# A change to a kernel

A Trainium2 kernel in Tile. Each change is traced through the code before it is run; then its result is given, and at the end why.

## The inputs

From the reference program:

~~~python
kernel_name = 'mk_gnn_preln_d1_gnn_r8_1a4c0d'
_drawn_inputs = setup_inputs
def setup_inputs(seed: int=0):
    np.random.seed(seed)
    _w = jnp.asarray
    def _rec_inputs():
        import jax
        import jax.numpy as jnp
        _gk = jax.random.key(seed)
        x = -0.0005121 + 1.001 * jax.random.normal(jax.random.fold_in(_gk, 1), (6250, 64), jnp.float32)
        _s = jax.random.randint(jax.random.fold_in(_gk, 2), (100000,), 0, 6250, jnp.int32)
        _d = jax.random.randint(jax.random.fold_in(_gk, 3), (100000,), 0, 6250, jnp.int32)
        _loop = jnp.arange(6250, dtype=jnp.int32)
        src = jnp.concatenate([_s, _d, _loop])
        dst = jnp.concatenate([_d, _s, _loop])
        _o = jnp.argsort(dst, stable=True)
        src = src[_o]
        dst = dst[_o]
        edge_attr_64 = -8.16379e-05 + 0.999858 * jax.random.normal(jax.random.fold_in(_gk, 12), (206250, 64), jnp.float32)
        return (x, src, dst, edge_attr_64)
    x, src, dst, edge_attr_64 = _rec_inputs()
    def _L0_gnn_setup():
        import jax, jax.numpy as jnp
        import numpy as np
        N_NODES = 6250
        N_EDGES = 200000
        HID = 64
        key = jax.random.key(seed)
        ks = jax.random.split(key, 8)
        node_feat = jax.random.normal(ks[0], (N_NODES, HID), dtype=jnp.float32)
        edge_feat = jax.random.normal(ks[1], (N_EDGES, HID), dtype=jnp.float32)
        src = jax.random.randint(ks[2], (N_EDGES,), 0, N_NODES, dtype=jnp.int32)
        dst = jax.random.randint(ks[3], (N_EDGES,), 0, N_NODES, dtype=jnp.int32)
        s1 = 1.0 / np.sqrt(HID)
        s2 = 1.0 / np.sqrt(2 * HID)
        W1 = jax.random.uniform(ks[4], (HID, 2 * HID), jnp.float32, -s1, s1)
        b1 = jax.random.uniform(ks[5], (2 * HID,), jnp.float32, -s1, s1)
        W2 = jax.random.uniform(ks[6], (2 * HID, HID), jnp.float32, -s2, s2)
        b2 = jax.random.uniform(ks[7], (HID,), jnp.float32, -s2, s2)
        return {'node_feat': node_feat, 'edge_feat': edge_feat, 'src': src, 'dst': dst, 'W1': W1, 'b1': b1, 'W2': W2, 'b2': b2}
    _L0_gnn_all = _L0_gnn_setup()
    _L0_gnn_in = {k: v for k, v in _L0_gnn_all.items() if k in ('W1', 'b1', 'W2', 'b2')}
    del _L0_gnn_all
    return {'x': x, 'src': src, 'dst': dst, 'edge_attr_64': edge_attr_64, 'L0_gnn_W1': _L0_gnn_in['W1'], 'L0_gnn_b1': _L0_gnn_in['b1'], 'L0_gnn_W2': _L0_gnn_in['W2'], 'L0_gnn_b2': _L0_gnn_in['b2']}
def setup_inputs(seed=0):
    import zlib
    import numpy as np
    out = dict(_drawn_inputs(seed))
    spreads = {}
    factors = {'L0_gnn_b1': 7.07, 'L0_gnn_b2': 3.761}
    for name, (base, spread) in spreads.items():
        noise = np.random.default_rng([zlib.crc32(name.encode()), seed]).standard_normal(out[name].shape)
        drawn = base * np.exp(spread * noise) if base else spread * noise
        out[name] = jnp.asarray(drawn.astype(out[name].dtype))
    for name, factor in factors.items():
        out[name] = (out[name] * factor).astype(out[name].dtype)
    return out
~~~

## The kernel

This version passes the check below. Parts that the changes do not touch are left out, as marked.

~~~python
import struct
from contextlib import ExitStack
import concourse.bass as bass
import concourse.tile as tile
from concourse import mybir
from concourse.bass import ds
from concourse.masks import make_identity
from concourse._compat import with_exitstack
F32 = mybir.dt.float32
BF16 = mybir.dt.bfloat16
I32 = mybir.dt.int32
I16 = mybir.dt.int16
U8 = mybir.dt.uint8
F8 = mybir.dt.float8e5
F32R = mybir.dt.float32r
AF = mybir.ActivationFunctionType
OP = mybir.AluOpType
AX = mybir.AxisListType
PSUM = bass.MemoryType.PSUM
P = 128
N = 6250
E = 206250
D = 64
HID = 128
EPS = 1e-5
NP = 126
J = 8
G = -(-E // (P * J))
GN = 256
GB = 2
W = 42
CN = 42
JQ = 4
JP = 3
CT = JQ * JP
CE = CT * P
CQ = JP * P
QS = (0, 9, 20, 24)
WQ = 18
QP = 32
assert WQ <= QP and JQ * QP == 128 and QS[-1] + WQ == CN
WR = 64
WR_BITS = 6
ACOLS = N + W + WR
GP = 20
GA = G - GP
EA = GA * P * J
JL = 4
assert (E - (G - 1) * P * J) <= P * JL and J % JL == 0
HI = 49
LO_BITS = 7
DST_BITS = 13
V = 3
SLOTS = 127
NX = 14
BT = 84
BN = V * BT
NW = 23
SB = 3
ST = 6
STEPS = BT // ST
FRESH = 8
SC = ST * V
TURNS = (13, 8, 3)
# ... lines 65 to 76 stand in the diff
TAKE = 0
PLACE = 3
GROUPS = (1, 3)
LAST_GROUPS = (1, 5)
LAYERS = {11: 2, 5: 2}
BY_VECTOR = 24
BTL = 56
PAIR = 2 * ST
WPC = 64
TILES = (NW - 1) * BT + BTL
NWIN = TILES - NX
NS = NWIN * V
IC = -(-NWIN // P)
PC = -(-IC // 2)
FAR = 16383
NC = NS // CN
CV = CN // V
assert NC * CN == NS and BN % CN == 0 and CV * V == CN and NX == CV
RC = P // JQ
NT = -(-NC // RC)
L1 = 256
NR = GN * P * J // L1 // P
Q1 = 64
QA = Q1 + P
assert Q1 % 32 == 0 and Q1 + 96 <= GA < QA
DUMP = N + 2
A8 = 8
WS = 4
WL = 2
WE = 4
MARK = 0x4300
DIGIT_BITS = 0x4200
ONE = 0x3c
TOP = 0x60
HOTS = 3
ROWS = 2
EB = 36
HT = 18
R = 7 * EB
assert EB % HT == 0 and HT % ST == 0 and 32 * WS == P and 32 * WL >= HI and STEPS % 2 == 0 and FRESH % 2 == 0
HEAD_US = 1.7
STEP_US = 1.04
GATHER_US = 1.3
WORDS_US = 1.7
LAND_US = 4.0
NEED_P = N - 31 * GP - 6
OPENING_US = 8.0
QUIET_GATHERS = 7
def four_bytes(byte):
    return struct.unpack("<f", bytes([byte] * 4))[0]
@with_exitstack
def gnn_kernel(ctx: ExitStack, tc: tile.TileContext, x, src_t, dst_t, dst_g, edge, w1, b1, w2, b2, out):
    nc = tc.nc
    start = [b * BN - (NX * V if b > SB else 0) for b in range(NW)] + [NS]
    while start[-1] < N:
        start.append(min(start[-1] + BN, N))
# ... lines 133 to 139 left out
    def block_of(n):
        b = min(n // STEPS, NW - 1)
        return b, n - b * STEPS
    consts = ctx.enter_context(tc.tile_pool(name="consts", bufs=1))
    dram = ctx.enter_context(tc.tile_pool(name="dram", bufs=1, space=bass.MemoryType.DRAM))
    ps = ctx.enter_context(tc.tile_pool(name="ps", bufs=2, space=PSUM))
    work = ctx.enter_context(tc.tile_pool(name="work", bufs=2))
# ... lines 147 to 152 left out
    kq = consts.tile([P, 2, R, 2, 2], BF16, name="kq")
    kv = consts.tile([P, R, 2, 2], BF16, name="kv")
    hotb = consts.tile([P, HOTS, HT, (WS + WL) * A8], I32, name="hotb")
    late = ctx.enter_context(tc.tile_pool(name="late", bufs=1))
# ... lines 157 to 162 left out
    src = pr.tile([P, GA * J], I32, name="src")
# ... lines 164 to 167 left out
    firstp_i = pr.tile([1, GP + GA % 2], I32, name="firstp_i")
    nc.scalar.dma_start(firstp_i.rearrange("o (q h k) -> o q h k", h=2, k=1),
                        dst_g[GA // 2:G // 2, :, 0:1].unsqueeze(0))
# ... lines 171 to 173 left out
    def load_x(k, queue):
        h0, h1 = thirds[k]
        h1 = min(h1, HI - 1)
        queue.dma_start(xl[:, h0:h1, :], x[h0 * P:h1 * P, :].rearrange("(h l) d -> l h d", l=P))
# ... lines 178 to 182 left out
    starts = small.tile([1, NT * RC], F32, name="starts")
    nc.vector.memset(starts, 0.0)
    ones = consts.tile([P, P], F32, name="ones")
    nc.vector.memset(ones, 1.0)
# ... lines 187 to 220 left out
    for k, of in enumerate((1.0 - W, 0.5, WQ - 0.5)):
        nc.gpsimd.memset(edge_w[:, k:k + 1], of)
    needed = small.tile([1, GP], F32, name="needed")
    nc.gpsimd.iota(needed, pattern=[[31, GP]], base=NEED_P, channel_multiplier=0,
                   allow_small_or_imprecise_dtypes=True)
# ... lines 226 to 229 left out
    row_n = pr.tile([1, RC, JQ], F32, name="row_n")
    for q in range(JQ):
        nc.gpsimd.iota(row_n[:, :, q], pattern=[[CN, RC]], base=QS[q], channel_multiplier=0,
# ... lines 233 to 263 left out
    pf = ps.tile([P, IC], F32, tag="po", name="pf", bufs=1)
# ... lines 265 to 267 left out
    bank = ps.tile([P, 512], F32, name="bank", bufs=1)
# ... lines 269 to 275 left out
    nhalf = small.tile([P, IC], F32, name="nhalf")
    nc.vector.tensor_scalar(nhalf, nfirst, -1.0, 0.5, op0=OP.mult, op1=OP.add)
    inside = small.tile([P, PC + 1], F32, name="inside")
    nc.vector.memset(inside, 0.0)
    begins = small.tile([P, NC], F32, name="begins")
    nc.vector.tensor_scalar(begins_i, begins_i, P - 1, None, op0=OP.bitwise_and)
    nc.vector.tensor_scalar(begins, begins_i, 0, None, op0=OP.is_equal)
    identb = consts.tile([P, P], BF16, name="identb")
    nc.vector.tensor_copy(identb, ident)
    def gather(rows, source, index, op=OP.bypass):
        nc.gpsimd.indirect_dma_start(out=rows, out_offset=None, in_=source,
                                     in_offset=bass.IndirectOffsetOnAxis(ap=index, axis=0), compute_op=op)
    limit = small.tile([P, IC], F32, name="limit")
    nc.gpsimd.memset(limit[:, :4], float(Q1 * P * J))
    nc.gpsimd.memset(limit[:, 4:], float(EA))
    first = small.tile([P, IC, 2], F32, name="first")
    first_i = small.tile([P, IC], I32, name="first_i")
    rows_of = {}
    def fetch_row(i):
        at = rows_at + i * L1 if i < 11 else squares_at + (i - 11) * L1
        rows_of[i] = agg[:, at:at + L1].bitcast(I32)
        gather(rows_of[i], dst_g.rearrange("q h (r k) -> (q h r) k", k=L1), row_i[:, i:i + 1])
    def seek(i0, n):
        for i in range(i0, i0 + n):
            nc.scalar.activation(agg[:, junk_at:junk_at + L1 // 2].bitcast(BF16), rows_of[i], AF.Sign,
                                 bias=nhalf[:, i:i + 1], accum_out=first[:, i, 1:2])
    def place(i0, n):
        to = first[:, i0:i0 + n, 0]
        nc.vector.scalar_tensor_tensor(to, first[:, i0:i0 + n, 1], -0.5, middle[:, i0:i0 + n],
                                       op0=OP.mult, op1=OP.add)
        nc.vector.tensor_tensor(first_i[:, i0:i0 + n], to, limit[:, i0:i0 + n], op=OP.min)
    rel = consts.tile([P, NT * RC, JQ, JP], BF16, name="rel")
    dst_p = consts.tile([P, GP, J], I32, name="dst_p")
    rel_p = dst_p.bitcast(F32)
    base_i = consts.tile([1, GP], I32, name="base_i")
    row2 = small.tile([P, GP], F32, name="row2")
    starts_i = small.tile([1, NC], I32, name="starts_i")
    cols = small.tile([P, NT + 1], F32, name="cols")
    cols_i = small.tile([P, NT], I32, name="cols_i")
    known = {}
    def chunk_starts(c0, c1, tag="po", bufs=1):
        px = ps.tile([P, GN], F32, tag=tag, name="pstart", bufs=bufs)
        for i in range(IC):
            a, z = max(-(-i * P // CV), c0), min(-(-(i + 1) * P // CV), c1)
            if a < z:
                nc.tensor.matmul(px[:1, a - c0:z - c0], first[:, i, 0:1], begins[:, a:z], start=True, stop=True)
        known["s", c0] = px
    def chunk_rows(c0, c1):
        px = known.pop(("s", c0))
        s = starts[:, c0:c1]
        nc.vector.tensor_scalar(s, px[:1, :c1 - c0], float(G * P * J - CE), None, op0=OP.min)
        nc.vector.tensor_copy(starts_i[:, c0:c1], s)
    def chunk_quarters(t0, t1):
        n = (t1 - t0) * RC
        assert n <= JP * RC
        quarters = late.tile([P, JP * RC, JQ], F32, tag="dstq", bufs=2, name="quarters")[0:1, :n]
        nc.vector.tensor_tensor(quarters, starts[:, t0 * RC:t1 * RC].unsqueeze(2).to_broadcast([1, n, JQ]),
                                row_e.unsqueeze(1).to_broadcast([1, n, JQ]), op=OP.add)
        known["q", t0] = quarters
    def chunk_columns(t0, t1, tag="po", bufs=1):
        px = ps.tile([P, NT + 1], F32, tag=tag, name="pcols", bufs=bufs)
        quarters = known.pop(("q", t0))
        rows = [(t, quarters[:, (t - t0) * RC:(t - t0 + 1) * RC, :]) for t in range(t0, t1)]
        if t0 == 0:
            rows.append((NT, row_n))
        for t, of in rows:
            nc.tensor.matmul(px[:, t:t + 1], of.rearrange("o c q -> o (c q)"), ones[0:1, 0:1], start=True, stop=True)
        known["t", t0] = px
    def chunk_index(t0, t1):
        px = known.pop(("t", t0))
        nc.vector.tensor_copy(cols_i[:, t0:t1], px[:, t0:t1])
        nc.vector.tensor_scalar(cols[:, t0:t1], px[:, t0:t1], -float(CN), float(CN * EA), op0=OP.mult, op1=OP.add)
        if t0 == 0:
            nc.vector.tensor_copy(cols[:, NT:], px[:, NT:])
    pvs = {}
    dsts = {}
    def fetch_dst(t):
        dsts[t] = late.tile([P, CQ], I32, tag="dstq", bufs=2, name="dstq")
        gather(dsts[t], dst_g.rearrange("q h (k o) -> (q h k) o", o=1), cols_i[:, t:t + 1])
    def chunk_nodes(t):
        dst = dsts.pop(t)
        relq = dst.bitcast(F32)
        nc.vector.tensor_scalar(relq, dst, cols[:, NT:], float(CN * RC * t), op0=OP.subtract, op1=OP.subtract)
        nc.vector.scalar_tensor_tensor(relq, iota_q, cols[:, t:t + 1], relq, op0=OP.subtract, op1=OP.max)
        known["n", t] = relq
    def chunk_turn(t):
        relq = known.pop(("n", t)).rearrange("r (p k) -> r k p", k=JP)
        pt = ps.tile([P, JP, P], F32, tag="po", name="pdst", bufs=1)
        for k in range(JP):
            nc.tensor.transpose(pt[:, k, :], relq[:, k, :], ident)
        nc.scalar.activation(rel[:, t * RC:(t + 1) * RC].rearrange("p c q k -> p (c q) k"),
                             pt.rearrange("p k r -> p r k"), AF.Copy)
    feats = {}
    bases = {}
    units = []
    for b in range(NW):
        c0 = start[b] // CN
        c1 = c0 + nodes(b) // CN
        units += [(b, c, min(c1 - c, GB), i) for i, c in enumerate(range(c0, c1, GB))]
    assert sum(unit[2] for unit in units) == NC
    of_block = [[u for u, unit in enumerate(units) if unit[0] == b] for b in range(NW)]
    first_edges = {}
    def load_chunk(u, k):
        if u >= len(units):
            return
        _, c, n, _ = units[u]
        if k == 0:
            first_edges[u] = nc.values_load_multi_w_load_instructions(
                starts_i[0:1, c:c + n], engines=[mybir.EngineType.SP], min_val=0, max_val=G * P * J - CE,
                skip_runtime_bounds_check_because="sums of edges before, at most that by a min")[1]
            feats[u] = {}
        if k < n:
            feats[u][k] = work.tile([P, CT, D], F32, name="feat", bufs=FEATS)
            nc.sync.dma_start(feats[u][k].rearrange("p (q k) d -> p q (k d)", q=JQ),
                              edge[ds(first_edges[u][k], CE), :].rearrange("(q p k) d -> p q (k d)", p=P, k=JP))
    def load(u):
        for k in range(GB):
            load_chunk(u, k)
    hot_of = {}
    by_node = {}
    def chunk_hot(u):
        _, c, n, _ = units[u]
        hot_of[u] = work.tile([P, GB, CT, WQ], F32, tag="hotf", name="hotf")
        nc.vector.tensor_tensor(hot_of[u][:, :n].rearrange("p c j w -> p (c j) w"),
                                rel[:, c:c + n].rearrange("p c q k -> p (c q k)").unsqueeze(2)
                                .to_broadcast([P, n * CT, WQ]),
                                iota[:, :WQ].unsqueeze(1).to_broadcast([P, n * CT, WQ]), op=OP.is_equal)
    def chunk_sum(u, c):
        _, _, n, i = units[u]
        at = (i * GB + c) * D
# ... lines 406 to 412 left out
    def take_sums(b):
# ... lines 414 to 438 left out
    def add_sums():
        for g, pa in to_add:
            done_at[g] = max(made)
            to = agg[:, ds(bases.pop(g), W)]
# ... lines 443 to 445 left out
    def group_hot(g):
        n = tiles_of(g)
        hot_g[g] = spare["hotp"][g % GB]
        nc.vector.tensor_tensor(hot_g[g][:, :n], rel_p[:, g - GA, :n].unsqueeze(2).to_broadcast([P, n, W]),
                                iota[:, :W].unsqueeze(1).to_broadcast([P, n, W]), op=OP.is_equal)
    def sum_group(g, tiles):
        b = g % GB
        pa = bank[:, 512 - GB * W:].rearrange("p (b w) -> p b w", b=GB)[:, b, :]
        hot = hot_g.pop(g)
# ... lines 455 to 460 left out
        to_add.append((g, sum_p))
    def read_bases(g, n):
        got = nc.values_load_multi_w_load_instructions(
            base_i[0:1, g - GA:g - GA + n], engines=[mybir.EngineType.DVE], min_val=0, max_val=N - 1,
# ... lines 465 to 481 left out
    def norm_var(k):
        h0, h1 = thirds[k]
        nc.vector.tensor_reduce(var[:, h0:h1], squares.pop(k), AX.X, OP.add)
# ... lines 485 to 493 left out
    def norm_h(k):
        h0, h1 = thirds[k]
        nc.vector.scalar_tensor_tensor(xh[:, h0:h1], xh[:, h0:h1], 0.0, wide(rs, h0, h1), op0=OP.max, op1=OP.mult)
        nc.sync.dma_start(table.rearrange("(l h) d -> l h d", l=P)[:, h0:h1, :], xh[:, h0:h1])
# ... lines 498 to 500 left out
        at = squares_at + 4 * L1 + h0 * D
# ... lines 502 to 505 left out
    def split_lower(k):
        h0, h1 = thirds[k]
        nc.vector.tensor_tensor(h2[:, h0:h1, D:], xh[:, h0:h1], uppers.pop(k), op=OP.subtract)
# ... lines 509 to 517 left out
    parts = [(0, Q1), (Q1, GA)]
    srcf = src.bitcast(F32)
    pts = {}
    def src_turn(k):
        a, z = parts[k]
        nc.scalar.activation(srcf[:, a * J:z * J], src[:, a * J:z * J], AF.Copy)
        pts[k] = ps.tile([P, J, P], F32, tag="pc", name="psrc")
# ... lines 525 to 539 left out
    nc.sync.dma_start(src[:, Q1 * J:], src_t[:, Q1 * J:GA * J])
# ... lines 541 to 546 left out
    nc.vector.tensor_copy(firstp, firstp_i[:, GA % 2:])
    pe = ps.tile([P, GP], F32, tag="po", name="pe", bufs=1)
    nc.tensor.matmul(pe, ones[0:1, :], firstp, start=True, stop=True)
    seek(0, 2)
    norm_var(0)
    place(0, 2)
    norm_center(2)
    norm_var(1)
    seek(2, 2)
# ... lines 556 to 558 left out
    seek(4, 3)
# ... lines 560 to 570 left out
    nc.sync.dma_start(src_p, src_t[:, GA * J:])
    nc.sync.dma_start(dst_p, dst_t.rearrange("p (g j) -> p g j", j=J)[:, GA:, :])
    for e in range(J // JL):
        part, of = slice(e * P * JL // J, (e + 1) * P * JL // J), slice((G - 1) * J + e * JL, (G - 1) * J + (e + 1) * JL)
        nc.sync.dma_start(src_p[part, (GP - 1) * J:(GP - 1) * J + JL], src_t[:P * JL // J, of])
        nc.sync.dma_start(dst_p[part, GP - 1, :JL], dst_t[:P * JL // J, of])
# ... lines 577 to 585 left out
    def fetch_words(i0, n, p, index):
        words_of[i0] = late.tile([P, 2, P], I32, name="words", bufs=2)
        for i in range(n):
            gather(words_of[i0][:p, i, :], packed_1[:, :] if i0 < 4 else packed[:, :], index[i])
    def fetch_pair(i0):
        n = min(2, IC - i0)
        fetch_words(i0, n, P, [first_i[:, i:i + 1] for i in range(i0, i0 + n)])
    unpacked = {}
    def unpack(i0, n, p, base, checked):
        words = words_of.pop(i0)[:p, :n]
        code = late.tile([P, 3, 2, 2, P], I16, name="code")
# ... lines 597 to 627 left out
    def turn_keys(i, p):
        code = unpacked[i]
        pk = ps.tile([P, 512], F32, tag="pv", name="pk").rearrange("s (q i k) -> s q i k", q=2, k=2)
# ... lines 631 to 634 left out
    def turn_values(i, p):
        code = unpacked.pop(i)
        pw = ps.tile([P, 512], F32, tag="po", name="pw", bufs=1)[:, :2 * P].rearrange("s (i k) -> s i k", k=2)
# ... lines 638 to 640 left out
    def in_ring(cols):
        for a, z, col in cols:
            while a < z:
                n = min(z - a, R - col % R)
                yield a, n, col % R
                a, col = a + n, col + n
    def key_copies(i, q, cols):
        pk = turned["k", i] if q == 0 else turned.pop(("k", i))
        for a, n, at in in_ring(cols):
# ... lines 650 to 653 left out
    def value_powers(i, cols):
        pw = turned.pop(("v", i))
        for a, n, at in in_ring(cols):
# ... lines 657 to 669 left out
    SX = (SB + 1) * BT - NX
    def columns(i):
        a, z = i * P, min(i * P + P, NWIN)
        mid = min(max(SX, a), z)
        return [(u - a, v - a, u + o) for u, v, o in ((a, mid, 0), (mid, z, NX)) if u < v]
    second_n = consts.tile([1, NX], I32, name="second_n")
    second_b = small.tile([NX, 1], F32, name="second_b")
    flags = {}
    def second_ends():
        ends = small.tile([P, IC + 1], F32, name="ends")
        nc.vector.memset(ends[:, IC:], float(EA))
        nc.vector.tensor_scalar(ends[:, :IC], first[:, :, 0], float(EA), None, op0=OP.min)
        pn = ps.tile([P, IC], F32, tag="po", name="pnext", bufs=1)
        nc.tensor.matmul(pn, shift[:, P:], ends[:, :IC], start=True, stop=False)
        nc.tensor.matmul(pn, shift[:, :P], ends[:, 1:], start=False, stop=True)
        flags["ends"], flags["next"] = ends, pn
    def second_flags():
        ends, pn = flags["ends"], flags.pop("next")
        flag = small.tile([P, IC], BF16, name="flag")
        nc.vector.scalar_tensor_tensor(flag, pn, -float(SLOTS), ends[:, :IC], op0=OP.add, op1=OP.is_gt)
        flags["flag"] = flag
    def second_ranks():
        flag = flags["flag"]
        prk = ps.tile([P, IC], F32, tag="po", name="prk", bufs=1)
        nc.tensor.matmul(prk, below, flag, start=True, stop=False)
        for i in range(IC - 1):
            nc.tensor.matmul(prk[:, i + 1:], onesb, flag[:, i:i + 1].to_broadcast([P, IC - 1 - i]),
                             start=False, stop=(i == IC - 2))
        flags["rank"] = prk
    def second_picks():
        flag, ends, prk = flags["flag"], flags["ends"], flags.pop("rank")
        fl = small.tile([P, 4, IC], F32, name="fl")
        rank, one = fl[:, 0, :], fl[:, 1, :]
        of = fl[:, 2:4, :].rearrange("p a i -> p i a")
        nc.vector.tensor_scalar(of[:, :, 0], nfirst, float(V), None, op0=OP.add)
        nc.vector.tensor_scalar(of[:, :, 1], ends[:, :IC], float(SLOTS), float(EA), op0=OP.add, op1=OP.min)
        nc.vector.tensor_scalar(one, nfirst, float(DUMP), None, op0=OP.subtract)
        nc.vector.scalar_tensor_tensor(rank, prk, 1.0, flag, op0=OP.add, op1=OP.mult)
        pick = late.tile([P, IC, NX], F32, tag="part", name="pick")
        nc.vector.tensor_tensor(pick, rank.unsqueeze(2).to_broadcast([P, IC, NX]),
                                iota[:, 1:NX + 1].unsqueeze(1).to_broadcast([P, IC, NX]), op=OP.is_equal)
        flags["pick"], flags["of"], flags["one"] = pick, of, one
    def second_words():
        pick, of, one = flags["pick"], flags["of"], flags["one"]
        pxn = ps.tile([P, 2 + NX], F32, tag="po", name="pxn", bufs=1)
        px, pn = pxn[:, :2], pxn[:, 2:]
        for i in range(IC):
            nc.tensor.matmul(px[:NX, :], pick[:, i, :], of[:, i, :], start=(i == 0), stop=(i == IC - 1))
        for i in range(IC):
            nc.tensor.matmul(pn[:1, :], one[:, i:i + 1], pick[:, i, :], start=(i == 0), stop=(i == IC - 1))
        flags["found"] = px, pn
    def second_found():
        px, pn = flags.pop("found")
        second_i = small.tile([NX, 1], I32, name="second_i")
        nc.vector.tensor_copy(second_i, px[:NX, 1:2])
        nc.vector.tensor_scalar(second_b, px[:NX, 0:1], float(V), None, op0=OP.subtract)
        nc.vector.tensor_scalar(second_n, pn[:1, :], float(DUMP), float(DUMP), op0=OP.add, op1=OP.min)
        flags["i"] = second_i
    def second_fetch():
        queue.insert(0, (WORDS_US / 2, lambda: fetch_words(2 * PC, 1, NX, [flags.pop("i")[:, :]])))
    RP = 4
    bad = small.tile([P, 2 + 2 * RP], F32, name="bad")
    sums_of = small.tile([P, 3], F32, name="sums_of")
    found = small.tile([1, 5], F32, name="found")
    def outside(k):
        over = ps.tile([P, 512], F32, tag="po", name="over", bufs=1)[:, :GP * J]
        nc.scalar.activation(over, rel_p.rearrange("p g j -> p (g j)"), AF.Relu, scale=1.0 if k else -1.0,
                             bias=edge_w[:, 0:1] if k else 0.0, accum_out=bad[:, k:k + 1])
    def inside_rel(n):
        part, k = divmod(n, 2)
        m = NC * CT // RP
        a = rel[:, :NC].rearrange("p c q k -> p (c q k)")[:, part * m:(part + 1) * m]
        over = ps.tile([P, 512], F32, tag="po", name="over", bufs=1)[:, :m]
        nc.scalar.activation(over, a, AF.Sign, scale=-1.0 if k else 1.0, bias=edge_w[:, 1 + k:2 + k],
                             accum_out=bad[:, 2 + n:3 + n])
    def limits():
        nc.vector.tensor_reduce(sums_of[:, 0:1], bad[:, :2], AX.X, OP.add)
        nc.vector.tensor_reduce(sums_of[:, 1:2], inside, AX.X, OP.add)
        nc.vector.tensor_reduce(sums_of[:, 2:3], bad[:, 2:], AX.X, OP.add)
        nc.vector.tensor_tensor(needed, row2[0:1, :], needed, op=OP.is_lt)
        nc.vector.tensor_reduce(found[:, 3:4], needed, AX.X, OP.max)
        pb = ps.tile([P, 3], F32, tag="po", name="pb", bufs=1)
        nc.tensor.matmul(pb, ones, sums_of, start=True, stop=True)
        known["b"] = pb
    odd_i = small.tile([1, 1], I32, name="odd_i")
    def limits_found():
        pb = known.pop("b")
        nc.vector.tensor_scalar(found[:, 0:1], pb[:1, 0:1], 0.0, None, op0=OP.is_gt)
        nc.vector.tensor_scalar(found[:, 1:2], pb[:1, 1:2], float(EA), None, op0=OP.not_equal)
        nc.vector.tensor_scalar(found[:, 2:3], pb[:1, 2:3], 2.0 * EA, None, op0=OP.not_equal)
        nc.vector.tensor_reduce(found[:, 4:5], found[:, :4], AX.X, OP.add)
        nc.vector.tensor_copy(odd_i, found[:, 4:5])
    made = [0, 0]
    NSTEP = -(-TILES // PAIR) * 2
    codes = {}
    hots = {}
    AHEAD = 2
    def encode(k):
        c, n = k * EB % R, min(EB, TILES - k * EB)
        at = work.tile([P, EB, 2, A8], BF16, name="at", bufs=1)
        of = work.tile([P, EB, 2, WE], BF16, name="of", bufs=1)
        for to, iota_k, m, key in ((at, iota_a, A8, kq[:, 0]), (of, iota_w, WE, kq[:, 1])):
            nc.vector.tensor_tensor(
                to[:, :n].rearrange("s i k (m o) -> s (i k) m o", o=2),
                iota_k.rearrange("s (m o) -> s m o", o=2).unsqueeze(1).to_broadcast([P, 2 * n, m // 2, 2]),
                key[:, c:c + n].rearrange("s i k o -> s (i k) o").unsqueeze(2).to_broadcast([P, 2 * n, m // 2, 2]),
                op=OP.is_equal)
        pairs_of = of[:, :n].rearrange("s i k (m o) -> s (i k) m o", o=2)
        nc.vector.tensor_tensor(pairs_of, pairs_of, kv[:, c:c + n].rearrange("s i k o -> s (i k) o").unsqueeze(2)
                                .to_broadcast([P, 2 * n, WE // 2, 2]), op=OP.mult)
        codes[k] = at, of
    def rows_of_tiles(j):
        if j * HT >= TILES:
            return
        at, of = codes[j * HT // EB]
        o, n = j * HT % EB, min(HT, TILES - j * HT)
        hot = hotb[:, j % HOTS]
        for k, c, m in ((0, 0, WS), (1, WS * A8, WL)):
            nc.vector.tensor_tensor(
                hot[:SLOTS, :n, c:c + m * A8].rearrange("s i (w a) -> s i w a", a=A8),
                at[:SLOTS, o:o + n, k].unsqueeze(2).to_broadcast([SLOTS, n, m, A8]),
                of[:SLOTS, o:o + n, k, :m].unsqueeze(3).to_broadcast([SLOTS, n, m, A8]), op=OP.mult)
        hots[j] = hot.bitcast(F8)
    def count(n):
        t0 = (n - 1) * ST
        m = min(PAIR, TILES - t0)
        pc = ps.tile([P, 1024], F32, tag="pc", name="pc")
        for j in range(m):
            hot = hots[(t0 + j) // HT][:, (t0 + j) % HT]
            nc.tensor.matmul(pc[:, j * WPC:j * WPC + HI], hot[:, :P], hot[:, P:P + HI], start=True, stop=True)
        b, s = block_of(n - 1)
        own = HI - (BY_VECTOR if n == NSTEP - 1 else 0)
        of = pc.bitcast(U8).rearrange("p (m h k) -> p h m k", h=WPC, k=4)
        for u, v, c in ring_runs(b, s * SC, s * SC + m * V):
            to = ring[:, :, c:c + v - u].rearrange("p h (m k) -> p h m k", k=V)
            u, v = u // V - s * ST, v // V - s * ST
            cuts = [0, PART[3], own] if s == STEPS - 2 else [0, own]
            for h0, h1 in zip(cuts, cuts[1:]):
                nc.scalar.activation(to[:, h0:h1], of[:, h0:h1, u:v, :V], AF.Copy)
            if own < HI:
                nc.vector.tensor_copy(to[:, own:], of[:, own:HI, u:v, :V])
    def products(b, a, z):
        if a == 0:
            pvs[b] = ps.tile([P, 512], F32, tag="pv", name="pv")[:, :columns_of_block(b)]
# ... lines 814 to 816 left out
    after = consts.tile([P, HI * D], F32, tag="x", name="after")
    XB = 4
    spare = {}
    at = [0]
# ... lines 821 to 830 left out
    tail = cut(NX * V)
    hids.append(spare["by_node"][:, :BN])
    hots_p = [cut(J * W) for _ in range(GB)]
    hids.append(hots_p[0][:, :BN])
    spare["hotp"] = [a.rearrange("p (j w) -> p j w", j=J) for a in hots_p]
    SECONDS = [(SB + 1) * STEPS + FRESH + 1 + 4 * k for k in range(-(-NX // 2))]
    def add_products(b):
        pv = pvs.pop(b)
# ... lines 839 to 845 left out
        if b == SB:
            for a, z, c in at_columns(b, n, n + NX * V):
                nc.vector.tensor_copy(tail[:, a - n:z - n], pv[:, c:c + z - a])
    def add_seconds(k):
        n = min(2, NX - k)
        node = nc.values_load_multi_w_load_instructions(
            second_n[0:1, k:k + n], engines=[mybir.EngineType.DVE], min_val=0, max_val=DUMP,
            skip_runtime_bounds_check_because="sums of a node's number and 0, at most DUMP by a min")[1]
# ... lines 854 to 857 left out
        b0, b1, slot = kept[g]
        assert all(b in stored for k in range(g) if kept[k][2] == slot for b in range(*kept[k][:2]))
# ... lines 860 to 870 left out
        b0, b1, slot = kept[g]
# ... lines 872 to 878 left out
    def mlp_hidden(b, k=0):
        n = start[b + 1] - start[b]
        made[b >= NW] = start[b + 1]
        ph = ps.tile([P, BN], F32, tag="pc" if k else "po", name="ph", bufs=2 if k else 1)
# ... lines 883 to 885 left out
    def mlp_product(b, k=0):
        hid = outs[b]
        po = ps.tile([P, 2, D], F32, tag="pc" if k else "po", name="po", bufs=2 if k else 1)
        for k in range(2):
            nc.tensor.matmul(po[:pairs[b], k, :], hid[:, k:2 * pairs[b]:2], w2s, start=True, stop=True)
        outs[b] = po
    def mlp_add(b):
        assert b in biased
        y = xs_of[b][:pairs[b]]
        nc.vector.tensor_tensor(y, outs.pop(b)[:pairs[b]], y, op=OP.add)
    def mlp_store(b):
        stored.add(b)
        nc.sync.dma_start(out[start[b]:start[b + 1], :].rearrange("(p k) d -> p k d", k=2), xs_of[b][:pairs[b]])
    parts_of = {}
    rows_of_h = {}
    def load_h(g):
        parts_of[g] = work.tile([P, J, D], F32, name="pfeat", bufs=ROWS)
        n = tiles_of(g)
        rows = edge[g * P * J:g * P * J + P * n, :].rearrange("(p e j) d -> e p (j d)", e=J // n, j=n)
        for e in range(J // n):
            nc.sync.dma_start(parts_of[g][e * P * n // J:(e + 1) * P * n // J, :n].rearrange("p j d -> p (j d)"),
                              rows[e])
    queue = []
    pool = [0.0]
    def fetch_h(g):
        if g >= G:
            return
        rows_of_h[g] = work.tile([P, J, D], F32, name="hrows", bufs=ROWS)
        for j in range(tiles_of(g)):
            queue.append((GATHER_US, lambda j=j: gather(
                rows_of_h[g][:, j, :], table[:, :], src_p[:, (g - GA) * J + j:(g - GA) * J + j + 1])))
        queue.append((0.0, lambda: fetched.setdefault(g, pool[0])))
    fetched = {}
    left = [1e9]
    def pool_until(us):
        while queue and pool[0] <= us and (left[0] > 0 or queue[0][0] == 0.0):
            cost, f = queue.pop(0)
            pool[0] += cost
            left[0] -= cost > 0.0
            f()
    def open_gathers(b):
        nc.gpsimd.tensor_copy(root[0:1], by_node[b][0:1, 0:1])
        left[0] = QUIET_GATHERS
        pool[0] = max(pool[0], clock((b + 1) * STEPS) + LAND_US)
    def add_rows(g):
        n = tiles_of(g)
        to = parts_of[g][:, :n]
        nc.vector.tensor_tensor(to, to, rows_of_h.pop(g)[:, :n], op=OP.add)
        fetch_h(g + ROWS)
    def features_h(g):
        read_bases(g, 1)
        sum_group(g, parts_of.pop(g))
        if g + ROWS < G:
            load_h(g + ROWS)
    fetch_pair(0)
    for g in range(GA, GA + 2):
        load_h(g)
    for i in range(7, IC):
        fetch_row(i)
    norm_scale()
    for f in unpack_pair(0):
        f()
    turn(0, P, columns(0))
    place(2, 5)
    src_merge(1)
# ... lines 951 to 964 stand in the diff
        src_hi = late.tile([P, GP * J], I32, tag="part", name="src_hi")
# ... lines 966 to 979 stand in the diff
        90: [lambda: chunk_quarters(2, NT)],
        93: [lambda: chunk_columns(2, NT)],
        95: [lambda: chunk_index(2, NT)],
        100: [lambda: outside(0), lambda: outside(1)],
        (NW - 1) * STEPS + 8: [limits],
        (NW - 1) * STEPS + 9: [limits_found],
    }
    for k, n in enumerate(CLEARS):
        before.setdefault(n, []).append(lambda k=k: clear(k, len(CLEARS)))
    for n in range(2 * RP):
        before.setdefault(106 + 14 * n, []).append(lambda n=n: inside_rel(n))
    for k in range(3):
        before.setdefault(SPLITS[k], []).append(lambda k=k: split_upper(k))
        before.setdefault(SPLITS[k] + 1, []).append(lambda k=k: split_lower(k))
    for n, f in zip(SECOND, (second_ends, second_flags, second_ranks, second_picks, second_words, second_found, second_fetch)):
        before.setdefault(n, []).append(f)
    def deadline(c):
        return c // EB * EB // ST - EB // ST + AHEAD - 1
    turns = {}
    tops = {}
    def encoded(n):
        return ((n - AHEAD) * ST // EB + 2) * EB
    def unpack_later(n, f):
        fs = []
        before.setdefault(n, []).append(lambda: fs.extend(f()))
        for k in range(4):
            before.setdefault(n + k, []).append(lambda k=k: fs[k]())
    def turn_later(n, i, p, cols):
        for k, f in TURN:
            (turns if f in "kv" else tops).setdefault(n + k, []).append(
                {"k": lambda: turn_keys(i, p), "v": lambda: turn_values(i, p), "0": lambda: key_copies(i, 0, cols),
                 "1": lambda: key_copies(i, 1, cols), "p": lambda: value_powers(i, cols)}[f])
    for i in range(1, IC):
        c0, c1 = columns(i)[0][2], columns(i)[-1][2] + columns(i)[-1][1] - columns(i)[-1][0]
        n = min((n for n in range(deadline(c0) + 1 - TURN[-1][0]) if n % STEPS in (TURNS if i > 2 else (2,)) and c1 - R <= encoded(n)),
                key=lambda n: (i > 2 and TURNS.index(n % STEPS), -n))
        if i > 1 and i % 2 == 0:
            k = 9 if i > 2 else 4
            before.setdefault(max(n - k - 16, 3), []).append(lambda i=i: i > 2 and queue.insert(
                0, (WORDS_US * 2, lambda: fetch_pair(i))))
# ... lines 1020 to 1026 stand in the diff
    for t in range(1, NT):
        n = 78 + 14 * t
        before.setdefault(n, []).append(lambda t=t: t > 1 and queue.insert(0, (GATHER_US, lambda: fetch_dst(t))))
        n = 33 if t == 1 else 87 + 14 * t
        before.setdefault(n, []).append(lambda t=t: chunk_nodes(t))
        before.setdefault(n + 2 + (t > 1), []).append(lambda t=t: chunk_turn(t))
    def clock(n):
        return n * HEAD_US if n < STEPS else STEPS * HEAD_US + (n - STEPS) * STEP_US
    for g in range(len(kept)):
        n = 40 + 4 * g if g < 2 else 94 if kept[g][2] == 2 else XB * g * STEPS + 10
        before.setdefault(n, []).append(lambda g=g: residual(g))
        before.setdefault(min(n + 12, NSTEP - 1), []).append(lambda g=g: add_b2(g))
    ready = []
    queued = set()
    later = {}
    def at_step(step, f, *a):
        later.setdefault(step, []).append(lambda: f(*a))
    def mlp(m, n, late):
        for k, f in zip((0, late, late + 1, late + 2), (mlp_hidden, mlp_product, mlp_add, mlp_store)):
            at_step(n + k, f, m)
    for b in range(NW):
        n = b * STEPS
        for u, at_c, at_h in zip(of_block[b], FIRST_CHUNKS if b == 0 else CHUNKS if b < NW - 1 else LAST_CHUNKS,
                                 FIRST_HOT_AT if b == 0 else HOT_AT if b < NW - 1 else LAST_HOT_AT):
            at_step(n + at_h, chunk_hot, u)
# ... lines 1052 to 1059 stand in the diff
    def add_later(n):
        upto = h_next
        def f():
            add_sums()
            for m in range(NW + 1, NB):
                if (start[m + 1] + 30) * (E / N) <= upto * P * J and m not in queued:
                    queued.add(m)
                    ready.append(m)
        at_step(n, f)
    assert len(PART) == FRESH + 1
    for n in range(NSTEP):
        b, s = block_of(n)
        for f in tops.get(n, []) + before.get(n, []):
            f()
        if n % 2:
            count(n)
        if n % (HT // ST) == 0:
            rows_of_tiles(n // (HT // ST) + 1)
        if n % (EB // ST) == AHEAD and n // (EB // ST) * EB + EB < TILES:
            encode(n // (EB // ST) + 1)
        if b and 1 <= s < FRESH:
            products(b - 1, PART[s], PART[s + 1])
        if b and s == FRESH:
            add_products(b - 1)
            if b - 1 > SB:
                ready.append(b - 1)
        if n in SECONDS:
            k = SECONDS.index(n)
            add_seconds(2 * k)
            if 2 * k + 2 >= NX:
                ready[:0] = range(SB + 1)
        if s in LAYERS and ready:
            mlp(ready.pop(0), n, LAYERS[s])
        for f in later.pop(n, []) + turns.pop(n, []):
            f()
        if n >= 3:
            if added in parts_of and fetched.get(added, 1e9) + LAND_US <= clock(n):
                add_rows(added)
                added += 1
            if s in (GROUPS if b < NW - 1 else LAST_GROUPS) and h_next < added:
                group_hot(h_next)
                at_step(n + 2, features_h, h_next)
                h_next += 1
                add_later(n + 5)
            if n == 3:
                pool[0] = clock(n - 1) + OPENING_US
            pool_until(clock(n) + LAND_US)
    left[0] = 1e9
    pool_until(2 * NSTEP * STEP_US)
    for n in sorted(later):
        for f in later[n]:
            f()
    add_sums()
    b = NW - 1
    take_sums(b)
    ends = [m for m in range(NW + 1, NB) if m not in queued and
            (start[m + 1] + 30) * (E / N) <= h_next * P * J] + ready
# ... lines 1117 to 1123 left out
    for g in range(added, min(h_next + ROWS, G)):
        add_rows(g)
        pool_until(1e9)
    def last_group(g):
# ... lines 1128 to 1131 left out
        if g + ROWS < G:
            add_rows(g + ROWS)
# ... lines 1134 to 1141 left out
    pieces.append(add_sums)
# ... lines 1143 to 1154 left out
    for g in range(GA, G):
        assert done_at[g] <= 31 * (g - GA) + NEED_P, (g, done_at[g], 31 * (g - GA) + NEED_P)
    order.__exit__(None, None, None)
    odd = nc.values_load(odd_i, min_val=0, max_val=4)
    with tc.If(odd > 0):
# ... lines 1160 to 1163 left out
        dst4 = [work.tile([P, P * J // 2], I32, tag="feat", bufs=FEATS, name="dst4") for _ in range(4)]
# ... lines 1165 to 1167 left out
        for which in (OP.min, OP.max):
# ... lines 1169 to 1171 left out
            diag2 = work.tile([P, P, 2], F32, tag="pfeat", bufs=ROWS, name="diag2")
            nc.vector.tensor_tensor(diag2, ident.unsqueeze(2).to_broadcast([P, P, 2]),
                                    top[:, :, 0].unsqueeze(1).to_broadcast([P, P, 2]), op=OP.mult)
            pe2 = ps.tile([P, GN], F32, tag="po", name="pe2", bufs=1)
            nc.tensor.matmul(pe2, ones, diag2.rearrange("p q h -> p (q h)"), start=True, stop=True)
# ... lines 1177 to 1182 left out
        with tc.For_i(0, G, 1) as g:
            feat = work.tile([P, J, D], F32, tag="pfeat", bufs=ROWS, name="feat2")
            hsrc = work.tile([P, J, D], F32, tag="hrows", bufs=ROWS, name="hsrc")
# ... lines 1186 to 1201 left out
            with tc.For_i(0, more, 1) as w:
                hot = work.tile([P, J, WR], F32, tag="hrows", bufs=ROWS, name="hotr")
# ... lines 1204 to 1206 left out
                pr2 = ps.tile([D, WR], F32, tag="po", name="pr2", bufs=1)
# ... lines 1208 to 1219 left out
def kernel(x, src, dst, edge_attr_64, L0_gnn_W1, L0_gnn_b1, L0_gnn_W2, L0_gnn_b2):
# ... lines 1221 to 1244 left out
    args = [nc.dram_tensor(f"in_{k}", a.shape, mybir.dt.from_np(a.dtype), kind="ExternalInput").ap()
            for k, a in arrays.items()]
    args.append(nc.dram_tensor("out_y", (N, D), F32, kind="ExternalOutput").ap())
# ... lines 1248 to 1251 left out
~~~

## The check

Each version is built for the chip and then run in the instruction-level simulator with its race detector on. The run must end, and the outputs must be finite and agree with the reference within bounds. A version can fail by a data race, a semaphore race, a deadlock, NaN or inf, wrong values, a read of memory that it has not written, or a refusal by the build. The simulator fills memory that was never written with NaN and refuses most reads of bytes that still belong to an earlier tile. Tile gives a tile its slot at its first write; tiles of one tag take their slots in the order in which the code first writes them, while other ready work may be reordered; a deadlock over slots is found when the kernel is built.

## Change 1, to the kernel above

~~~diff
--- before.py
+++ after.py
@@ -65,12 +65,13 @@
 TURN = ((0, "k"), (1, "0"), (2, "1"), (2, "v"), (3, "p"))
 SPLITS = (9, 10, 11)
 CLEARS = (61, 47, 33, 19, 17)
-SECOND = (10, 11, 12, 13, 14, 15, 16)
+SECOND = (18, 19, 20, 21, 22, 23, 24)
 PART = (0, 0, 12, 12, 24, 24, 36, 36, HI)
 CHUNKS = ((9, 9), (11, 11), (13, 13))
 FEATS = 6
-FIRST_CHUNKS = ((13, 13), (14, 14), (14, 14))
-FIRST_HOT_AT = (11, 12, 14)
+FIRST_CHUNKS = ((12, 12), (14, 14), (15, 15))
+FIRST_HOT_AT = (10, 12, 14)
+FIRST_TAKE = 2
 LAST_CHUNKS = ((5, 5), (9, 9))
 HOT_AT = (3, 6, 10)
 LAST_HOT_AT = (3, 6)
@@ -951,14 +952,11 @@
     everything = packed.rearrange("(q k) o -> q (k o)", k=P * J)
     nc.sync.dma_start(everything[Q1:], dstn[:, 1])
     nc.sync.dma_start(everything[:Q1], dstn[:Q1, 0])
-    fetch_pair(2)
     chunk_starts(0, 2 * RC, "pc", 2)
     encode(0)
     rows_of_tiles(0)
     chunk_rows(0, 2 * RC)
     chunk_quarters(0, 2)
-    chunk_columns(0, 2, "pc", 2)
-    seek(7, 4)
     pools[0].__exit__(None, None, None)
     ring = ctx.enter_context(pools[1]).tile([P, HI, (STEPS + FRESH) * SC], F32R, name="ring")
     def first_loads():
@@ -966,14 +964,16 @@
         table_rows(src_p, src_hi)
         load(0)
     before = {
-        1: [lambda: norm_h(0), lambda: chunk_index(0, 2), lambda: fetch_dst(0), lambda: fetch_dst(1)],
-        2: [lambda: norm_h(1), lambda: norm_h(2), lambda: [fetch_h(g) for g in range(GA, GA + ROWS)]],
-        3: [first_loads, lambda: seek(11, 2)],
+        1: [lambda: norm_h(0)],
+        2: [lambda: chunk_columns(0, 2, "po", 1), lambda: chunk_index(0, 2), lambda: fetch_dst(0), lambda: fetch_dst(1),
+            lambda: fetch_pair(2), lambda: norm_h(1), lambda: norm_h(2), lambda: [fetch_h(g) for g in range(GA, GA + ROWS)]],
+        3: [first_loads],
         4: [lambda: load(1)],
-        5: [lambda: seek(13, IC - 13), lambda: load(2)],
-        6: [lambda: place(7, IC - 7)],
-        8: [lambda: chunk_nodes(0)],
-        9: [lambda: chunk_turn(0)],
+        5: [lambda: seek(7, 2), lambda: load(2)],
+        6: [lambda: seek(9, 2), lambda: chunk_nodes(0)],
+        7: [lambda: chunk_turn(0), lambda: seek(11, 2)],
+        8: [lambda: seek(13, IC - 13)],
+        12: [lambda: place(7, IC - 7)],
         16: [find_groups],
         87: [lambda: chunk_starts(2 * RC, NC)],
         89: [lambda: chunk_rows(2 * RC, NC)],
@@ -1020,7 +1020,7 @@
             unpack_later(n - k, lambda i=i: unpack_pair(i))
         assert n <= (NW - 1) * STEPS + 7
         turn_later(n, i, P, columns(i))
-    n = 23
+    n = 36
     assert n + TURN[-1][0] <= deadline(SX)
     unpack_later(n - 4, lambda: unpack(2 * PC, 1, NX, second_b, NX))
     turn_later(n, 2 * PC, NX, [(0, NX, SX)])
@@ -1052,8 +1052,8 @@
             for c in range(units[u][2]):
                 at_step(n + at_c[c], chunk_sum, u, c)
         if b < NW - 1:
-            at_step(n + STEPS + TAKE, take_sums, b)
-            at_step(n + STEPS + TAKE, open_gathers, b)
+            at_step(n + STEPS + (TAKE if b else FIRST_TAKE), take_sums, b)
+            at_step(n + STEPS + (TAKE if b else FIRST_TAKE), open_gathers, b)
             for u in of_block[b]:
                 at_step(n + STEPS + PLACE, chunk_place, u)
     h_next = added = GA
~~~

### Trace

1. The diff, hunk by hunk.
 - Constants: `SECOND` goes from 10..16 to 18..24. Block 0's sums move to steps 12, 14 and 15, its hots to 10, 12 and 14. `FIRST_TAKE = 2` is new.
 - Opening: `fetch_pair(2)` (tag "words"), `chunk_columns(0, 2, "pc", 2)` and `seek(7, 4)` leave the code before `pools[0].__exit__`.
 - `before`: columns now use PSUM tag "po" at step 2, with index, `fetch_dst` and `fetch_pair(2)` there. Seeks run at steps 5 to 8, `chunk_nodes(0)` at 6, `chunk_turn(0)` at 7, `place(7, ...)` at 12.
 - The second set's turn moves from `n = 23` to 36, its unpack from 19 to 32 (tags "words", "code", "pv", "po").
 - Block 0's `take_sums` and `open_gathers` move from step 14 to 16.

2. Numbers. STEPS = 84/6 = 14, TILES = 22*84+56 = 1904, NWIN = 1890, IC = 15, PC = 8, R = 252, SX = 4*84-14 = 322.

3. `SECOND` against its inputs. `second_ends` reads `first[:, :, 0]` for all 15 columns. The last are written by `place(7, IC - 7)` at step 12, and 12 < 18. `second_found` at 23 sets `flags["i"]`, and `second_fetch` at 24 queues its pop. The first reader of `second_n` is `SECONDS[0]` = 56+8+1 = 65.

4. Is the queued fetch issued before the unpack at 32? `pool[0]` starts at 11.4 at step 3. Sixteen row gathers of 1.3 run until 32.2 at step 17. `open_gathers` at 16 sets `left` to 7; two go to the tail of those gathers and four more by step 22, so 1 is left at step 24 with `pool[0]` = 37.4 against clock(24)+4 = 38.2. The fetch goes out at 24. Had it not, step 28 reopens the gathers. `words_of[16]` exists at 32.

5. Block 0's sums. `chunk_hot` u0, u1, u2 at 10, 12, 14 use two "hotf" buffers; each is registered after the sums that free the older slot. The last sum is at 15, the take at 16, the place at 17. `rel` for chunks 0 to 31 comes from `chunk_turn(0)` at 7, before `chunk_hot` at 10. The first group add needs 21.8+4 = 25.8 <= clock(16) = 25.88, so its hot is at 17 and its sum at 19, after the take.

6. Seeks. Rows 7 to 14 lie in `agg`; rows 11 to 14 occupy `squares_at` up to `+ 4 * L1`. The splits write from `squares_at + 4 * L1`, at step 9 or later, and the first clear is at 17. The seeks end at 8, so no seek follows a clear in program order.

7. `chunk_columns(0, ...)` at step 2. It appends `row_n`, and `row_n = pr.tile(...)`. It now runs after `pools[0].__exit__` and after step 1's `count(1)`, the first write of `ring`. Whether `pr` is `pools[0]` stands in left-out lines. If it is, this is a read of a closed pool's tile, whose treatment the printed lines do not show. It remains an open risk. For tag "dstq" the order is quarters, dst 0, dst 1 over two buffers; quarters is freed by the column matmuls. In "po", the tile is freed by `chunk_index` in the same step, and `turn_values(1)` takes it at 4.

8. The assert after `n = 36`: `deadline(322)` = 8*36/6 - 6 + 1 = 43, and 36+3 = 39 <= 43, so it holds. Ring reuse: 336-252 = 84 <= `encoded(36)` = (5+2)*36 = 252. `encode(8)`, which covers tiles 288 to 323, is at step 44, after 39.

9. Who holds tag "code" at step 32? `code = late.tile([P, 3, 2, 2, P], I16, name="code")` comes from `late`, bufs=1, with no own `bufs`. There is one slot. It stays in use until `turn_values(i, p)` pops the last column of its pair.
 - i = 2: columns 256..322 and 336..398. `deadline(256)` = 37, so n < 35 with n % 14 == 2. `encoded(16)` = 144 is below 398-252 = 146; `encoded(30)` = 216 is enough. Thus n = 30 and k = 4: `unpack_pair(2)` begins at 26, and i = 2 is turned at 30 to 33.
 - i = 3 shares that code tile. Its columns are 398..526; `deadline(398)` = 66-6+1 = 61, so n < 59. It needs (n-2)//6 + 2 >= 8, so n >= 38. The key prefers n % 14 == 13 and the largest: n = 55. Keys turn at 55, values at 57.
 So pair 2's code is live from 26 to 57.

10. Does the old timing fit one slot? Second set: unpack at 19, values turned at 25, then pair 2 at 26. Pair 4: `deadline(526)` = 79, n = 69, unpack at 60, after 57. The passing schedule never overlaps two code tiles.

11. The new schedule. The second set's `unpack(2 * PC, ...)` at 32 makes a second code tile while pair 2's still has readers at 55 and 57. Could the scheduler bring i = 3's turn forward to free the slot? `turn_keys(3)` writes a `pk` tile of tag "pv" and `turn_values(3)` a `pw` tile of tag "po", bufs=1. In code order the second set's `pk` is at 36 and its `pw` at 38, before i = 3's. Tiles of one tag are first written in code order, so `pw` of i = 3 cannot take its slot before `pw` of the second set.

12. The cycle. The second code's write waits for the release of pair 2's code. That waits for the transposes of `turn_values(3)` into `pw`(3). `pw`(3) waits in "po" behind `pw`(second). `pw`(second) reads the second code. Tag "pv" closes a like cycle through `turn_keys`. It depends on no timing. Lines 597 to 627, which fill `unpacked`, are left out; yet `code = unpacked[i]` and `code = unpacked.pop(i)` in the turn functions and the axis of 2 for the pair show that the turns read this tile.

13. Other "late" tags: the third "words" tile, at 24, takes the slot of pair 0, unpacked in the opening, while pair 2's words last until 26. `pick` (tag "part") lives at 21 and 22, after `src_hi` at step 3.

14. Weighing. The slot cycle on "code" is certain on every schedule and is found while the kernel is built. The `row_n` read after the pool exit is possible, but rests on unseen lines. The forecast is a deadlock over slots.

Verdict before the run: it deadlocks (chance of passing: 6 in 100).

### Result

The version deadlocked.

~~~text
DeadlockException: Deadlock detected!
Tile code_1297 (needed by I-1300, InstTensorScalarPtr from kernel.py::605) is waiting for a slot of tag 'code' (without tag= or offset=, a tile's tag is its name) of pool 'late' (bufs=1); all of that tag's slots are held by code_1125.
Tile feat_1441 (needed by I-1442, InstDMACopy from kernel.py::390) is waiting for a slot of tag 'feat' (without tag= or offset=, a tile's tag is its name) of pool 'work' (bufs=6); all of that tag's slots are held by feat_1054, feat_1068, feat_1109, feat_1123, feat_1175, feat_1189.
If the tiles on a line above must be live at the same time, raise bufs= for their tag or give some of them another tag.
  line 1248, in kernel: with tile.TileContext(nc) as tc:
~~~

## Trying a fix

Steps 9 to 12 found this fault: `code_1297`, needed by I-1300, is the second set's tile at step 32, and `code_1125` is pair 2's, held from step 26 to 57. The `feat_1441` line likely only follows. The second set must finish before step 26, hence earlier `SECOND` steps.

~~~diff
--- before.py
+++ after.py
@@ -66,5 +66,5 @@
 SPLITS = (9, 10, 11)
 CLEARS = (61, 47, 33, 19, 17)
-SECOND = (18, 19, 20, 21, 22, 23, 24)
+SECOND = (12, 12, 12, 13, 14, 15, 16)
 PART = (0, 0, 12, 12, 24, 24, 36, 36, HI)
 CHUNKS = ((9, 9), (11, 11), (13, 13))
@@ -1021,5 +1021,5 @@
         assert n <= (NW - 1) * STEPS + 7
         turn_later(n, i, P, columns(i))
-    n = 36
+    n = 23
     assert n + TURN[-1][0] <= deadline(SX)
     unpack_later(n - 4, lambda: unpack(2 * PC, 1, NX, second_b, NX))
~~~

`second_ends` is appended behind `place(7, IC - 7)` in step 12. The fetch enters the queue at 16, where `pool[0]` = 29.6 is below 29.88 and `left` is 7, so its words exist before the unpack at 19. Values turn at 25, before pair 2's unpack at 26. The late `row_n` read and the left-out `find_groups` remain risks; the build reached slot scheduling past the former, so a pass is likelier than not. Chance of passing: 77 in 100.

The patched version passed the check.

The pass confirms that ending the second set before pair 2's unpack removes the deadlock, and that the `row_n` read at step 2 passes; no chip ran it. It cures the fault, giving up the later turn and most of `SECOND`'s shift. "Must finish before step 26" holds only while pair 2 stays there and `code` has one slot. `deadline(256)` = 37 would let i = 2 turn as late as 34 if its residue `(2,)` were changed too. A second `code` slot, which the message offers, would also end this wait if SBUF has room. The second slot was not run.

## Why change 1 failed

The deciding rule stands under "The check": tiles of one tag are first written in the order of the code. A tile in a single slot cannot be followed by another until its last reader is done, and that reader cannot write a later tile of another tag ahead of an earlier one there. Before the change, `n = 23` protected these lines: the second set's values were turned at step 25, just before `unpack_pair(2)` at 26.

On a chip. The build stops while the instructions are being ordered, so no program exists and nothing reaches a chip.

The trace in hindsight. The forecast was right. Steps 9, 11 and 12 decided it, and the pass with the earlier turn bears them out. Step 10's contrast with the old timing recounts correctly.

Step 12 inferred the readers from `code = unpacked[i]` because the unpack body is left out; the message and the pass support it. Step 7 named a second possible fault, the `row_n` read after the pool exit, and rested on left-out lines. The patched version keeps that read at step 2 and passes, so it is no fault for this check.

To carry over. When a step constant moves an unpack or load in a software schedule, list the first write and last read of every tile that shares a tag with it, and count the tag's slots. Where the new tile needs a slot that is still held, check whether the holder's last reader must itself wait for work that needs the new tile, for example through data or through the order of first writes in another tag, however many slots that tag has.
